# A change to a kernel

A Trainium2 kernel in raw Bass. Each change is traced through the code before it is run; then its result is given, and at the end why.

## The inputs

From the reference program:

~~~python
kernel_name = 'mk_xattn_ffn_d1_seqx_r8_3e4707'
~~~

The reference program's inputs, by name, type and shape:

~~~text
x: float32 [32, 64, 512]
ctx_4096: float32 [32, 64, 512]
pos_BxS2: int32 [32, 64]
mask_BxSxS2_ik0: int32 [32, 64, 64]
L0_xattn_Wq: float32 [512, 4096]
L0_xattn_Wk: float32 [512, 1024]
L0_xattn_Wv: float32 [512, 1024]
L0_xattn_Wo: float32 [4096, 512]
L0_ffn_weight: float32 [512, 512]
L0_ffn_bias: float32 [512]
L0_ffn_gate_w: float32 [8, 512]
L0_ffn_in_channel_scale: float32 [8, 512]
L0_ffn_out_channel_scale: float32 [8, 512]
~~~

## The kernel

This version passes the check below. Parts that the changes do not touch are left out, as marked.

~~~python
import concourse.bass as bass
from concourse import mybir
from contextlib import ExitStack
F32 = mybir.dt.float32
F32R = mybir.dt.float32r
I32 = mybir.dt.int32
ALU = mybir.AluOpType
ACT = mybir.ActivationFunctionType
AX = mybir.AxisListType
def attention_ffn(nc, x, ctx_in, pos, mask, wq, wk, wv, wo, ffn_w, ffn_bias, gate_w, in_scale, out_scale,
                  rope, out):
    B, S, E = x.shape
    D = 128
    H, KVH = wq.shape[1] // D, wk.shape[1] // D
    HG = H // KVH
    NE = gate_w.shape[0]
    MAXPOS = rope.shape[0]
    P = 128
    EC = E // P
    QT = 4
    TILES = B * S // P
    PAIRS = TILES // QT
    BT = PAIRS * P
    SLOTS = QT * KVH
    KQ = 1 + HG
    PROJ = KQ + 1
    CH = PROJ + HG
# ... lines 28 to 30 left out
    SCALE = float(D) ** -0.5
# ... lines 32 to 34 left out
    PLACE = [STREAM.index(c) for c in range(CH)]
    assert CH % RING == 0 and PROJ % WRING == 0 and BT == 512 and 2 * S == P and KVH == TJ + PAIRS + 2
# ... lines 37 to 44 left out
    with stack:
        def sb(name, shape, dt=F32):
            return stack.enter_context(nc.sbuf_tensor(name, shape, dt))
        def sem(name):
            return stack.enter_context(nc.semaphore(name))
        xT_hi, xT_lo = (sb(n, [P, EC, 2 * BT], F32R) for n in ("xT_hi", "xT_lo"))
        cT_hi, cT_lo = (sb(n, [P, EC, 2 * BT], F32R) for n in ("cT_hi", "cT_lo"))
        acc = sb("acc", [P, 2 * PAIRS, E])
        cosT, sinT = sb("cosT", [P, 2 * BT]), sb("sinT", [P, 2 * BT])
        w_hi, w_lo = (sb(n, [P, WRING, EC, P], F32R) for n in ("w_hi", "w_lo"))
        wo_hi, wo_lo = (sb(n, [P, HG, E], F32R) for n in ("wo_hi", "wo_lo"))
        raw = sb("raw", [P, RING, E])
# ... lines 57 to 70 stand in the diff
        srec = sb("srec", [P, 2, 4])
        c_tile, x_tile, f_tile, fT = (sb(n, [P, E]) for n in ("c_tile", "x_tile", "f_tile", "fT"))
        rows = sb("rows", [P, 2 * P])
        pos_i = sb("pos_i", [P, TILES], I32)
        pos_f, pos_w = sb("pos_f", [P, TILES]), sb("pos_w", [P, TILES])
        pos_one, pos_first = sb("pos_one", [P, 1], I32), sb("pos_first", [P, PAIRS], I32)
        s_stat, s_mv = sb("s_stat", [P, PAIRS, 6]), sb("s_mv", [P, PAIRS, 2])
        s_var, s_rstd = sb("s_var", [P, PAIRS]), sb("s_rstd", [P, PAIRS])
        half = sb("half", [P, PAIRS])
        x_stat, f_stat = sb("x_stat", [P, 6]), sb("f_stat", [P, 6])
        x_mv, f_mv = sb("x_mv", [P, 2]), sb("f_mv", [P, 2])
        x_var, f_var = sb("x_var", [P, 1]), sb("f_var", [P, 1])
        x_rstd, f_rstd = sb("x_rstd", [P, 1]), sb("f_rstd", [P, 1])
        gateT = sb("gateT", [P, EC, NE])
        sgnT = sb("sgnT", [P, EC, E], F32R)
        in_sc, out_sc = sb("in_sc", [P, E], F32R), sb("out_sc", [P, E], F32R)
        route, routeT = sb("route", [P, P]), sb("routeT", [P, P], F32R)
        rexp = sb("rexp", [P, NE])
        rmax, rsum, rrec = sb("rmax", [P, 1]), sb("rsum", [P, 1]), sb("rrec", [P, 1])
        bias_b = sb("bias_b", [P, E])
        y = sb("y", [P, E])
# ... lines 92 to 98 stand in the diff
        C_BANK, X_BANK = [aux, sc_ps, tr_ps, o_ps[0]], [chunk[0], chunk[2], o_ps[1], aux]
        ROWS_BANK, SGN_BANK, GATE_BANK = [sc_ps, tr_ps], [sc_ps, tr_ps, o_ps[0], aux], o_ps[1]
        x_first = [x_tile, f_tile, fT, y]
        class FfnBuffers:
            def __init__(self, stat, mv, var, rstd, bank, tile, tile_T, route, routeT, rexp, rmax, rsum, rrec, xs_hi, xs_lo, y):
                self.stat, self.mv, self.var, self.rstd = stat, mv, var, rstd
                self.bank, self.tile, self.tile_T = bank, tile, tile_T
                self.route, self.routeT, self.rexp = route, routeT, rexp
                self.rmax, self.rsum, self.rrec = rmax, rsum, rrec
                self.xs_hi, self.xs_lo, self.y = xs_hi, xs_lo, y
        in_slot = FfnBuffers(f_stat[:, :], f_mv[:, :], f_var[:, :], f_rstd[:, :], aux[:, :], f_tile[:, :], fT[:, :], route[:, :], routeT[:, :], rexp[:, :],
# ... lines 110 to 117 stand in the diff
        PROJ_BANK = [1, 2, 0, 1, 2, 1]
        raw_in = [sem(f"raw_in{r}") for r in range(RING)]
        x_in, c_in, rows_in, mask_in, res_in = (sem(n) for n in ("x_in", "c_in", "rows_in", "mask_in", "res_in"))
        pos_in, gate_in, fw_in, sc_in, bias_in = (sem(n) for n in ("pos_in", "gate_in", "fw_in", "sc_in", "bias_in"))
        out_done = sem("out_done")
        c_first_in, x_first_in = ([sem(f"{n}{p}") for p in range(PAIRS)] for n in ("c_first_in", "x_first_in"))
        pos_first_ok, rows_first_in, route_ok = sem("pos_first_ok"), sem("rows_first_in"), sem("route_ok")
        waits_passed, ident_ok, zeros_ok, consts = (sem(n) for n in ("waits_passed", "ident_ok", "zeros_ok", "consts"))
        pos1, pos2, gate_tr, gate_ok = (sem(n) for n in ("pos1", "pos2", "gate_tr", "gate_ok"))
        fw_neg, fw_sgn, fw_tr, fw_ok, sc_hi, sc_lo = (sem(n) for n in ("fw_neg", "fw_sgn", "fw_tr", "fw_ok", "sc_hi", "sc_lo"))
# ... lines 128 to 137 stand in the diff
        x_tr, x_hi, x_lo, c_tr, c_hi, c_lo = (sem(n) for n in ("x_tr", "x_hi", "x_lo", "c_tr", "c_hi", "c_lo"))
        f_st1, f_st2, f_st3, f_st4, fn_ok = (sem(n) for n in ("f_st1", "f_st2", "f_st3", "f_st4", "fn_ok"))
        fn_tr, fn_T, lg_done, rm_ok, re_ok, rr_ok = (sem(n) for n in ("fn_tr", "fn_T", "lg_done", "rm_ok", "re_ok", "rr_ok"))
        rt_ok, rt_tr, rt_hi, rt_lo = (sem(n) for n in ("rt_ok", "rt_tr", "rt_hi", "rt_lo"))
        isc_done, xs_ok, xs_h, xs_l, osc_done, osc_ok = (sem(n) for n in ("isc_done", "xs_ok", "xs_h", "xs_l", "osc_done", "osc_ok"))
        f_done, biased, y_mul, y_ok = (sem(n) for n in ("f_done", "biased", "y_mul", "y_ok"))
        LAST_STEPS = 8
        block = stack.enter_context(nc.Block())
        class Slot:
            def __init__(self, q, g, ffn, intake):
                self.q, self.g = q, g
# ... lines 149 to 152 left out
                self.attn = n is None or 1 <= n <= SLOTS
                self.wo = n is None or n >= 2
                self.first_attn, self.first_proj = n == 1, n == 0
# ... lines 156 to 158 left out
                side = q % 2
                self.side = side
                self.wo_side = side if not isinstance(g, int) or g >= 2 else 1 - side
                self.new_mask = isinstance(g, int) and g == 0 and (n is None or 0 < n < SLOTS)
        def last_tile(p):
            return TILES - PAIRS + p, PAIRS + p, at_end[p]
        def run_slots(eng, slot, last_step):
            quarter(eng, slot, 0, False, True)
            with eng.Fori(1, QT - 1) as q:
                quarter(eng, slot, q, True, True)
            quarter(eng, slot, QT - 1, True, False)
# ... lines 170 to 176 stand in the diff
            slot(Slot(q, 0, False, False))
            slot(Slot(q, 1, False, False))
            with eng.Fori(TJ, TJ + PAIRS) as g:
                slot(Slot(q, g, has_ffn, has_intake))
            with eng.Fori(TJ + PAIRS, KVH) as g:
                slot(Slot(q, g, False, False))
        def jobs_of(s):
            i = s.g - TJ
            t = ((s.q + 1) * PAIRS + i, (1 - s.side) * PAIRS + i)
            f = ((s.q - 1) * PAIRS + i, (1 - s.side) * PAIRS + i)
            return t, f
        def one(tile):
            return slice(tile, tile + 1) if isinstance(tile, int) else bass.ds(tile, 1)
        def span(start, n):
            return slice(start, start + n) if isinstance(start, int) else bass.ds(start, n)
        def row(buffer, tile):
            return buffer[:, one(tile), :].rearrange("p a n -> p (a n)")
        def row_of(dram, t):
            return dram[bass.ds(t, 1)].rearrange("a p n -> (a p) n")
        def by_chunk(bank):
# ... lines 197 to 202 stand in the diff
        @block.sync
        def _(sp):
            def load_tile(t):
                sp.wait_ge(c_tr, t)
                sp.dma_start(c_tile[:, :], row_of(ctx_t, t)).then_inc(c_in, 16)
                sp.wait_ge(x_tr, t)
                sp.dma_start(x_tile[:, :], row_of(x_t, t)).then_inc(x_in, 16)
            def load_weights(s):
                for n in range(CH):
                    if s.first_proj and n == RING:
                        load_constants()
# ... lines 214 to 218 left out
                    if not (s.first_proj and n < RING):
                        sp.wait_ge(wsplit_lo, s.U * CH + n - RING + 1)
                    if c < PROJ:
                        src = (wk_c[:, :, bass.ts(grp, D)] if c == 0 else
                               wv_c[:, :, bass.ts(grp, D)] if c == PROJ - 1 else
                               wq_c[:, :, bass.ts(grp * HG + (c - 1), D)])
                        sp.dma_start(raw[:, r, :].rearrange("p (c n) -> p c n", n=P), src).then_inc(raw_in[r], 16)
                    else:
                        sp.dma_start(raw[:, r, :], wo[bass.ts(grp * HG + (c - PROJ), D), :]).then_inc(raw_in[r], 16)
            def load_mask(q):
                for h in range(2):
                    sp.dma_start(msk[h * S:(h + 1) * S, :, :].rearrange("s n (b t) -> s n b t", b=2),
                                 mask_t[bass.ds(q * PAIRS, PAIRS)].rearrange("n s b t -> s n b t")).then_inc(mask_in, 16)
            def load_constants():
                load_mask(0)
                sp.dma_start(fw, ffn_w.rearrange("(c p) n -> p c n", p=P)).then_inc(fw_in, 16)
                sp.wait_ge(zeros_ok, 4)
                sp.dma_start(gate_raw[0:NE, :], gate_w).then_inc(gate_in, 16)
                for k in range(3):
                    sp.dma_start(in_raw[32 * k:32 * k + NE, :], in_scale).then_inc(sc_in, 16)
                    sp.dma_start(out_raw[32 * k:32 * k + NE, :], out_scale).then_inc(sc_in, 16)
                sp.dma_start(bias_b[:, :], ffn_bias.rearrange("(a n) -> a n", a=1).to_broadcast([P, E])).then_inc(bias_in, 16)
            def slot(s):
# ... lines 242 to 250 left out
                if s.number == SLOTS:
                    for h in range(HG):
                        n = s.U * CH + h
                        sp.wait_ge(wsplit_lo, n - RING + 1)
                        sp.dma_start(raw[:, n % RING, :], wo[bass.ts((KVH - 1) * HG + h, D), :]).then_inc(raw_in[n % RING], 16)
# ... lines 256 to 258 left out
                sp.dma_start(c_first[:, p, :], row_of(ctx_t, p)).then_inc(c_first_in[p], 16)
            run_slots(sp, slot, lambda s, step, p: None)
        @block.gpsimd
        def _(pool):
            def gather_rows(dst, positions):
                return nc.gpsimd.indirect_dma_start(dst, None, rope, bass.IndirectOffsetOnAxis(ap=positions, axis=0))
            nc.gpsimd.memset(ident[:, :], 0.0).then_inc(ident_ok, 1)
            pool.wait_ge(ident_ok, 1)
            nc.gpsimd.affine_select(out=ident[:, :], in_=ident[:, :], compare_op=ALU.not_equal, fill=1.0,
                                    base=0, pattern=[[-1, P]], channel_multiplier=1).then_inc(ident_ok, 1)
            nc.gpsimd.memset(half[:, :], -0.5).then_inc(consts, 1)
# ... lines 270 to 276 stand in the diff
            nc.gpsimd.tensor_tensor(s_rstd[:, :], s_var[:, :], half[:, :], ALU.pow).then_inc(x_st4, PAIRS)
            def split_lo(s, n):
                c = STREAM[n] if s.proj else PROJ + n
                pool.wait_ge(wsplit_hi, s.U * CH + n + 1)
                if c < PROJ:
                    hi, lo = flat(w_hi[:, c % WRING, :, :]), flat(w_lo[:, c % WRING, :, :])
                else:
                    hi, lo = wo_hi[:, c - PROJ, :], wo_lo[:, c - PROJ, :]
                nc.gpsimd.tensor_tensor(lo, raw[:, n % RING, :], hi.bitcast(F32), ALU.subtract).then_inc(wsplit_lo, 1)
            def gather(t):
# ... lines 287 to 303 left out
            def slot(s):
                t, f = jobs_of(s) if s.ffn or s.intake else (None, None)
                if s.intake:
                    gather(t[0])
                    x_root(t[0])
                if s.ffn:
                    f_root(f[0], in_slot)
                if s.proj:
                    for n in range(3):
                        split_lo(s, n)
# ... lines 314 to 320 stand in the diff
                    nc.gpsimd.memset(scores[:, :, :], MASKED).then_inc(fill_ok, 1)
# ... lines 322 to 329 stand in the diff
                    pool.wait_ge(bias_in, 16)
                if s.new_mask:
                    wait_alone(pool, shifted, s.U * PAIRS)
                    nc.gpsimd.memset(scores[:, :, :], MASKED).then_inc(fill_ok, 1)
                if s.number == SLOTS:
                    for n in range(HG):
                        split_lo(s, n)
            def last_step(s, step, p):
                f, place, b = last_tile(p)
                if step == 0 and p == 0:
                    wait_alone(pool, roped, SLOTS * KQ)
                    nc.gpsimd.memset(swp[:, 0, :], 0.0).then_inc(route_ok, 1)
# ... lines 342 to 351 left out
        def _(act):
            def copy(dst, src):
                return nc.scalar.activation(dst, src, ACT.Copy)
            def split_hi(s, n):
                c = STREAM[n] if s.proj else PROJ + n
                r = n % RING
                act.wait_ge(raw_in[r], 16 * ((CH // RING) * s.U + n // RING + 1))
                if c < PROJ:
                    if not (s.first_proj and c < WRING):
                        act.wait_ge(proj_done, s.U * PROJ + c - WRING + 1)
                    hi = flat(w_hi[:, c % WRING, :, :])
                else:
                    if s.wo:
                        act.wait_ge(outproj_done, (s.U - 1) * PAIRS)
                    hi = wo_hi[:, c - PROJ, :]
                copy(hi, raw[:, r, :]).then_inc(wsplit_hi, 1)
            def v_in_rows(s):
# ... lines 369 to 385 stand in the diff
                    act.wait_ge(outproj_done, (s.U - 2) * PAIRS + p + 1)
                copy(oT_hi[:, p, :, :].rearrange("p h (b s) -> p b h s", b=2),
                     o_ps[p % 2][:, :].rearrange("p (b h s) -> p b h s", b=2, h=HG)).then_inc(o_hi, 1)
            def swap(s, j):
                bank = chunk[PROJ_BANK[j]]
                act.wait_ge(proj_done, s.U * PROJ + j + 1)
                if j >= 2:
                    act.wait_ge(roped, s.U * KQ + j - 1)
                elif not s.first_proj:
                    act.wait_ge(roped, s.U * KQ - j)
                b = swp[:, j % 2, :]
                copy(b[0:D // 2, :], bank[D // 2:D, :])
                copy(b[D // 2:D, :], bank[0:D // 2, :]).then_inc(swapped, 1)
            def v_out(s):
                act.wait_ge(proj_done, (s.U + 1) * PROJ)
                if s.first_proj:
                    act.wait_ge(sc_lo, 2)
                else:
                    act.wait_ge(v_tr, s.U)
                copy(vT[:, :], chunk[PROJ_BANK[PROJ - 1]][:, :]).then_inc(vT_ok, 1)
            def c_split(t, place):
                act.wait_ge(c_tr, t + 1)
                copy(cT_hi[:, :, span(place * P, P)], by_chunk(aux)).then_inc(c_hi, 1)
            def rope_tables(t, place):
                act.wait_ge(rows_tr, t + 1)
                copy(cosT[:, span(place * P, P)], aux[:, 0:P])
                copy(sinT[:, span(place * P, P)], aux[:, P:2 * P]).then_inc(rope_ok, 1)
            def x_split(t, place):
                act.wait_ge(x_tr, t + 1)
                copy(xT_hi[:, :, span(place * P, P)], by_chunk(aux)).then_inc(x_hi, 1)
            def f_transposed(f, b):
                act.wait_ge(fn_tr, f + 1)
                copy(b.tile_T, b.bank).then_inc(fn_T, 1)
            def router_exp(f, b):
                act.wait_ge(rm_ok, f + 1)
                nc.scalar.activation(b.rexp, b.bank[:, 0:NE], ACT.Exp, bias=b.rmax, accum_out=b.rsum).then_inc(re_ok, 1)
            def route_hi(f, b):
                act.wait_ge(rt_tr, f + 1)
                copy(b.routeT, b.bank[:, 0:P]).then_inc(rt_hi, 1)
            def xs_split(f, b):
                act.wait_ge(xs_ok, f + 1)
                copy(b.xs_hi, b.tile_T).then_inc(xs_h, 1)
            def out_scales(f, b):
# ... lines 429 to 431 left out
                copy(b.y, b.bank).then_inc(osc_ok, 1)
# ... lines 433 to 437 left out
            def slot(s):
                t, f = jobs_of(s) if s.ffn or s.intake else (None, None)
                if s.attn:
                    v_in_rows(s)
                if s.proj and not s.first_proj:
                    split_hi(s, 0)
                    split_hi(s, 1)
                if s.attn:
                    exp_pair(s, 0)
                if s.intake:
                    c_split(*t)
                if s.proj:
                    split_hi(s, 2)
                if s.attn:
                    exp_pair(s, 1)
# ... lines 453 to 464 stand in the diff
                    for n in range(HG):
                        split_hi(s, n)
                if s.ffn:
                    f_transposed(f[0], in_slot)
                if s.proj:
# ... lines 470 to 476 stand in the diff
                if s.proj:
                    split_hi(s, 4)
# ... lines 479 to 485 stand in the diff
                if s.proj:
                    split_hi(s, 6)
                    swap(s, 2)
                    split_hi(s, 7)
                if s.first_proj:
                    ffn_constants()
                if s.attn:
                    out_hi(s, 3)
                if s.ffn:
                    xs_split(f[0], in_slot)
# ... lines 496 to 513 left out
            def ffn_constants():
                act.wait_ge(gate_tr, 1)
                copy(gateT[:, :, :], by_chunk(GATE_BANK)[:, :, 0:NE]).then_inc(gate_ok, 1)
                act.wait_ge(sc_in, 16 * 6)
                copy(in_sc[:, :], in_raw[:, :]).then_inc(sc_hi, 1)
                copy(out_sc[:, :], out_raw).then_inc(sc_hi, 1)
                for c in range(EC):
                    act.wait_ge(fw_tr, c + 1)
                    copy(sgnT[:, c, :], SGN_BANK[c][:, :]).then_inc(fw_ok, 1)
            def first_quarter():
                for p in range(PAIRS):
                    act.wait_ge(c_tr, p + 1)
                    copy(cT_hi[:, :, bass.ts(p, P)], by_chunk(C_BANK[p])).then_inc(c_hi, 1)
                split_hi(first_slot, 0)
                for p in range(PAIRS):
                    act.wait_ge(x_tr, p + 1)
                    copy(xT_hi[:, :, bass.ts(p, P)], by_chunk(X_BANK[p])).then_inc(x_hi, 1)
                split_hi(first_slot, 1)
                for i in range(PAIRS // 2):
                    act.wait_ge(rows_tr, 2 * i + 2)
                    copy(cosT[:, bass.ts(i, 2 * P)], ROWS_BANK[i][:, 0:2 * P])
                    copy(sinT[:, bass.ts(i, 2 * P)], ROWS_BANK[i][:, 2 * P:4 * P]).then_inc(rope_ok, 2)
# ... lines 536 to 543 left out
        def _(dve):
            def lo_of(dst, src, hi):
                return nc.vector.tensor_tensor(dst, src, hi.bitcast(F32), ALU.subtract)
            def add_out(s, p):
                dve.wait_ge(outproj_done, (s.U - 2) * PAIRS + p + 1)
                a = row(acc, s.wo_side * PAIRS + p)
                nc.vector.tensor_tensor(a, chunk[OUT_BANK[p]][:, :], a, ALU.add).then_inc(added, 1)
            def soft_a(s, p):
# ... lines 552 to 562 left out
                sc = scores[:, p, :].rearrange("p (a t) -> p a t", t=S)
                nc.vector.tensor_reduce(mx, sc, AX.X, ALU.max).then_inc(maxed, 1)
                dve.wait_ge(maxed, n + 1)
                if not (s.first_attn and p < 2):
                    dve.wait_ge(probs_tr, n - 1)
                nc.vector.tensor_tensor(probs[:, p % 2, :, :, :].rearrange("p a b t -> p (a b) t"), sc,
                                        mx.unsqueeze(2).to_broadcast([P, 4, S]), ALU.subtract).then_inc(shifted, 1)
            def soft_b(s, p):
                n = (s.U - 1) * PAIRS + p
                e = probs[:, p % 2, :, :, :].rearrange("p a b t -> p (a b) t")
                dve.wait_ge(exped, n + 1)
                nc.vector.tensor_reduce(ssum[:, p % 2, :], e, AX.X, ALU.add).then_inc(summed, 1)
                dve.wait_ge(summed, n + 1)
                nc.vector.reciprocal(srec[:, p % 2, :], ssum[:, p % 2, :]).then_inc(recd, 1)
# ... lines 577 to 588 stand in the diff
                      o_ps[p % 2][:, :].rearrange("p (b h s) -> p b h s", b=2, h=HG),
                      oT_hi[:, p, :, :].rearrange("p h (b s) -> p b h s", b=2)).then_inc(o_lo, 1)
            def rotate(s, j):
# ... lines 592 to 610 stand in the diff
                dve.wait_ge(rows_tr, t)
                nc.vector.tensor_scalar(pos_one[:, :], pos_f[:, one(t)], 0.0, float(MAXPOS - 1), ALU.max, ALU.min).then_inc(pos_ok, 1)
            def tile_stats(src, stat, mv, var, st1, st2, st3, n):
                nc.vector.bn_stats(stat, src).then_inc(st1, 1)
                wait_alone(dve, st1, n + 1)
                nc.vector.bn_aggr(mv, stat).then_inc(st2, 1)
                dve.wait_ge(st2, n + 1)
                nc.vector.tensor_scalar(var, mv[:, 1:2], EPS, None, ALU.add).then_inc(st3, 1)
            def x_stats(t):
                dve.wait_ge(x_in, 16 * (t - PAIRS + 1))
                tile_stats(x_tile[:, :], x_stat[:, :], x_mv[:, :], x_var[:, :], x_st1, x_st2, x_st3, t)
            def x_norm(t):
                dve.wait_ge(x_st4, t + 1)
                nc.vector.tensor_scalar(x_tile[:, :], x_tile[:, :], x_mv[:, 0:1], x_rstd[:, :],
                                        ALU.subtract, ALU.mult).then_inc(xn_ok, 1)
            def c_lo_split(t, place):
                dve.wait_ge(c_hi, t + 1)
                lo_of(cT_lo[:, :, span(place * P, P)], by_chunk(aux), cT_hi[:, :, span(place * P, P)]).then_inc(c_lo, 1)
            def x_lo_split(t, place):
                dve.wait_ge(x_hi, t + 1)
                lo_of(xT_lo[:, :, span(place * P, P)], by_chunk(aux), xT_hi[:, :, span(place * P, P)]).then_inc(x_lo, 1)
            def f_stats(f, place, b):
                tile_stats(row(acc, place), b.stat, b.mv, b.var, f_st1, f_st2, f_st3, f)
            def f_norm(f, place, b):
                dve.wait_ge(f_st4, f + 1)
                nc.vector.tensor_scalar(b.tile, row(acc, place), b.mv[:, 0:1], b.rstd,
                                        ALU.subtract, ALU.mult).then_inc(fn_ok, 1)
            def router_max(f, b):
                dve.wait_ge(lg_done, f + 1)
                nc.vector.tensor_reduce(b.rmax, b.bank[:, 0:NE], AX.X, ALU.max, negate=True).then_inc(rm_ok, 1)
            def routing(f, b):
# ... lines 642 to 644 left out
                nc.vector.tensor_scalar(b.route[:, 0:96].rearrange("p (a n) -> p a n", n=32)[:, :, 0:NE],
                                        b.rexp.unsqueeze(1).to_broadcast([P, 3, NE]), b.rrec, None,
                                        ALU.mult).then_inc(rt_ok, 1)
            def route_lo(f, b):
                dve.wait_ge(rt_hi, f + 1)
                lo_of(b.routeT[64:96, :], b.bank[64:96, 0:P], b.routeT[64:96, :]).then_inc(rt_lo, 1)
            def scale_in(f, b):
                dve.wait_ge(isc_done, f + 1)
                nc.vector.tensor_tensor(b.tile_T, b.bank, b.tile_T, ALU.mult).then_inc(xs_ok, 1)
            def finish(f, b):
                dve.wait_ge(f_done, f + 1)
                dve.wait_ge(osc_ok, f + 1)
                nc.vector.tensor_tensor(b.y, b.bank, b.y, ALU.mult).then_inc(y_mul, 1)
            def slot(s):
                t, f = jobs_of(s) if s.ffn or s.intake else (None, None)
                if s.intake:
                    pick_positions(t[0])
                    x_stats(t[0])
                if s.ffn:
                    dve.wait_ge(added, s.q * KVH * PAIRS)
# ... lines 665 to 670 stand in the diff
                    soft_a(s, 0)
                if s.ffn:
                    f_norm(*f, in_slot)
                if s.intake:
                    c_lo_split(*t)
                if s.wo:
                    add_out(s, 1)
                if s.attn:
                    soft_b(s, 0)
                    soft_a(s, 1)
                if s.wo:
                    add_out(s, 2)
# ... lines 683 to 689 stand in the diff
                    add_out(s, 3)
# ... lines 691 to 700 stand in the diff
                    rotate(s, 0)
                if s.attn:
                    out_lo(s, 1)
                if s.ffn:
# ... lines 705 to 711 stand in the diff
                    out_lo(s, 2)
                if s.ffn:
                    route_lo(f[0], in_slot)
                if s.proj:
                    rotate(s, 2)
                if s.first_proj:
                    scales_lo()
                if s.ffn:
                    scale_in(f[0], in_slot)
                if s.attn:
                    out_lo(s, 3)
# ... lines 723 to 748 left out
            def first_positions():
# ... lines 750 to 752 left out
                nc.vector.tensor_scalar(pos_w[:, :], pos_f[:, :], 0.0, float(MAXPOS), ALU.is_lt, ALU.mult).then_inc(pos2, 1)
# ... lines 754 to 759 left out
            def first_quarter():
                for p in range(PAIRS):
# ... lines 762 to 764 left out
                    here = bass.ts(p, P)
                    lo_of(cT_lo[:, :, here], by_chunk(C_BANK[p]), cT_hi[:, :, here]).then_inc(c_lo, 1)
                for p in range(PAIRS):
                    dve.wait_ge(x_st1, p + 1)
                    nc.vector.bn_aggr(s_mv[:, p, :], s_stat[:, p, :]).then_inc(x_st2, 1)
                dve.wait_ge(x_st2, PAIRS)
                nc.vector.tensor_scalar(s_var[:, :].unsqueeze(2), s_mv[:, :, 1:2], EPS, None, ALU.add).then_inc(x_st3, PAIRS)
                dve.wait_ge(x_st4, PAIRS)
                for p in range(PAIRS):
                    nc.vector.tensor_scalar(x_first[p][:, :], acc[:, p, :], s_mv[:, p, 0:1], s_rstd[:, p:p + 1],
                                            ALU.subtract, ALU.mult).then_inc(xn_ok, 1)
                for p in range(PAIRS):
                    dve.wait_ge(x_hi, p + 1)
                    here = bass.ts(p, P)
                    lo_of(xT_lo[:, :, here], by_chunk(X_BANK[p]), xT_hi[:, :, here]).then_inc(x_lo, 1)
# ... lines 780 to 790 stand in the diff
                lo_of(in_sc[32:64, :], in_raw[32:64, :], in_sc[32:64, :]).then_inc(sc_lo, 1)
                lo_of(out_sc[32:64, :], out_raw[32:64, :], out_sc[32:64, :]).then_inc(sc_lo, 1)
            first_positions()
            first_quarter()
            run_slots(dve, slot, last_step)
        @block.tensor
        def _(pe):
            def transpose(dst, src):
                return nc.tensor.transpose(dst, src, ident[:, :])
            def transpose_tile(bank, src):
                for c in range(EC):
                    last = transpose(bank[:, bass.ts(c, P)], src[:, bass.ts(c, P)])
                return last
            def split_products(bank, operands):
                last, n = None, len(operands)
                for i, (a_hi, a_lo, b_hi, b_lo) in enumerate(operands):
                    nc.tensor.matmul(bank, a_hi, b_hi, start=i == 0, stop=False)
                    nc.tensor.matmul(bank, a_hi, b_lo, start=False, stop=False)
                    last = nc.tensor.matmul(bank, a_lo, b_hi, start=False, stop=i == n - 1)
                return last
            def out_proj(s, p):
# ... lines 812 to 816 left out
                elif p == 0:
                    pe.wait_ge(cos_done, (s.U - 1) * KQ + 3)
                elif p == 1:
                    pe.wait_ge(vT_ok, s.U)
                else:
                    pe.wait_ge(cos_done, (s.U - 1) * KQ + 5)
                if p == 0:
                    pe.wait_ge(wsplit_lo, SLOTS * CH + HG if s.after_last else s.U * CH)
                pe.wait_ge(o_lo, n + 1)
                split_products(chunk[OUT_BANK[p]][:, :],
                               [(oT_hi[:, p, h, :], oT_lo[:, p, h, :], wo_hi[:, h, :], wo_lo[:, h, :])
                                for h in range(HG)]).then_inc(outproj_done, 1)
# ... lines 829 to 836 stand in the diff
            def scores_of(s, p):
                n = (s.U - 1) * PAIRS + p
                pe.wait_ge(roped, s.U * KQ)
                if not (s.first_attn and p == 0):
                    pe.wait_ge(masked, n)
                for hp in range(HG // 2):
                    for b in range(2):
                        at = 2 * p + b
                        last = nc.tensor.matmul(sc_ps[:, bass.ts(2 * hp + b, S)], qT[:, hp, bass.ts(at, P)],
                                                kT[:, bass.ts(at, S)], start=True, stop=True)
                last.then_inc(scores_done, 1)
            def probs_T(s, p):
                n = (s.U - 1) * PAIRS + p
                pe.wait_ge(probs_ok, n + 1)
# ... lines 851 to 869 stand in the diff
                if j < 3 and s.wo:
                    pe.wait_ge(added, (s.U - 2) * PAIRS + 2 + j)
                elif j == 0 and not s.first_proj:
                    pe.wait_ge(vT_ok, s.U)
                elif j == 1 and not s.first_proj:
                    pe.wait_ge(cos_done, s.U * KQ)
                elif j == 2 and not s.first_proj:
                    pe.wait_ge(cos_done, (s.U - 1) * KQ + 3)
                elif j >= 3:
                    pe.wait_ge(cos_done, s.U * KQ + [1, 2, 4][j - 3])
                pe.wait_ge(wsplit_lo, s.U * CH + PLACE[j] + 1)
                src_hi, src_lo = (xT_hi, xT_lo) if 0 < j < PROJ - 1 else (cT_hi, cT_lo)
                here = span(s.side * BT, BT)
                split_products(chunk[PROJ_BANK[j]][:, :],
                               [(w_hi[:, j % WRING, c, :], w_lo[:, j % WRING, c, :], src_hi[:, c, here], src_lo[:, c, here])
                                for c in range(EC)]).then_inc(proj_done, 1)
            def t_context(t):
                pe.wait_ge(c_in, 16 * (t - PAIRS + 1))
                transpose_tile(aux, c_tile).then_inc(c_tr, 1)
# ... lines 889 to 902 left out
            def t_logits(f, b):
                pe.wait_ge(fn_T, f + 1)
                for c in range(EC):
                    last = nc.tensor.matmul(b.bank[:, 0:NE], b.tile_T[:, bass.ts(c, P)], gateT[:, c, :],
                                            start=c == 0, stop=c == EC - 1)
                last.then_inc(lg_done, 1)
            def t_route(f, b):
                pe.wait_ge(rt_ok, f + 1)
                transpose(b.bank[:, 0:P], b.route).then_inc(rt_tr, 1)
            def t_in_scales(f, b):
                pe.wait_ge(rt_lo, f + 1)
                for c in range(EC):
                    last = nc.tensor.matmul(b.bank[:, bass.ts(c, P)], in_sc[:, bass.ts(c, P)], b.routeT,
# ... lines 916 to 920 left out
            def t_product(f, b):
                pe.wait_ge(osc_ok, f + 1)
                pe.wait_ge(xs_l, f + 1)
                for c in range(EC):
                    nc.tensor.matmul(b.bank, b.xs_hi[:, bass.ts(c, P)], sgnT[:, c, :], start=c == 0, stop=False)
                    last = nc.tensor.matmul(b.bank, b.xs_lo[:, bass.ts(c, P)], sgnT[:, c, :],
                                            start=False, stop=c == EC - 1)
                last.then_inc(f_done, 1)
            def slot(s):
                if s.number == 1:
                    pe.wait_ge(gate_ok, 1)
                    pe.wait_ge(fw_ok, EC)
# ... lines 933 to 936 left out
                if s.attn:
# ... lines 938 to 943 left out
                if s.attn:
# ... lines 945 to 949 left out
                if s.attn:
# ... lines 951 to 956 left out
                if s.attn:
# ... lines 958 to 964 left out
                if s.attn:
# ... lines 966 to 971 left out
                if s.attn:
# ... lines 973 to 978 left out
                if s.first_proj:
                    ffn_constants()
                if s.attn:
# ... lines 982 to 1000 left out
            def first_quarter():
# ... lines 1002 to 1011 left out
                for p in range(PAIRS):
# ... lines 1013 to 1015 left out
                    transpose(bank[:, bass.ts(i, P)], rows_first[:, p, 0:P])
                    transpose(bank[:, bass.ts(2 + i, P)], rows_first[:, p, P:2 * P]).then_inc(rows_tr, 1)
            def ffn_constants():
# ... lines 1019 to 1021 left out
                transpose_tile(GATE_BANK, gate_raw).then_inc(gate_tr, 1)
                pe.wait_ge(fw_sgn, EC)
                for c in range(EC):
                    for o in range(EC):
                        last = transpose(SGN_BANK[c][:, bass.ts(o, P)], fw[:, o, bass.ts(c, P)])
# ... lines 1027 to 1050 left out
~~~

## The check

Each version is built for the chip and then run in the instruction-level simulator with its race detector on. The run must end, and the outputs must be finite and agree with the reference within bounds. A version can fail by a data race, a semaphore race, a deadlock, NaN or inf, wrong values, a read of memory that it has not written, or a refusal by the build. The simulator fills memory that was never written with NaN and refuses most reads of bytes that still belong to an earlier tile.

## Change 1, to the kernel above

~~~diff
--- before.py
+++ after.py
@@ -57,14 +57,14 @@
         qT = sb("qT", [P, HG // 2, 2 * BT])
         kT = sb("kT", [P, BT])
         vT = sb("vT", [P, BT])
-        v = sb("v", [P, PAIRS, D])
+        v_hi, v_lo = (sb(n, [P, PAIRS, D], F32R) for n in ("v_hi", "v_lo"))
         oT_hi, oT_lo = (sb(n, [P, PAIRS, HG, P], F32R) for n in ("oT_hi", "oT_lo"))
         scores = sb("scores", [P, PAIRS, 2 * P])
         msk = sb("msk", [P, PAIRS, P], I32)
         probs = sb("probs", [P, 2, 2, 2, S])
-        pT = sb("pT", [P, 2, 2, 2 * P])
+        pT_hi, pT_lo = (sb(n, [P, 2, 2 * P], F32R) for n in ("pT_hi", "pT_lo"))
         swp = sb("swp", [P, 2, BT])
-        rot = sb("rot", [P, 2, BT])
+        rot = sb("rot", [P, BT])
         ident = sb("ident", [P, P])
         smax = sb("smax", [P, 2, 4])
         ssum = sb("ssum", [P, 2, 4])
@@ -92,7 +92,7 @@
         xs_hi, xs_lo = sb("xs_hi", [P, E], F32R), sb("xs_lo", [P, E], F32R)
         four_tiles = qT[:, :, :].rearrange("p a (b n) -> p (a b) n", n=E)
         fw, c_first, rows_first = acc[:, PAIRS:2 * PAIRS, :], four_tiles, scores
-        in_raw, out_raw, gate_raw = vT, v[:, :, :].rearrange("p a n -> p (a n)"), c_tile
+        in_raw, out_raw, gate_raw = vT, probs[:, :, :, :, :].rearrange("p k a b t -> p (k a b t)"), c_tile
         chunk = [stack.enter_context(nc.psum_tensor(f"chunk{i}", [P, 512], F32)) for i in range(3)]
         sc_ps, tr_ps, aux = (stack.enter_context(nc.psum_tensor(n, [P, 512], F32)) for n in ("sc_ps", "tr_ps", "aux"))
         o_ps = [stack.enter_context(nc.psum_tensor(f"o_ps{i}", [P, 512], F32)) for i in range(2)]
@@ -110,8 +110,9 @@
                              rmax[:, :], rsum[:, :], rrec[:, :], xs_hi[:, :], xs_lo[:, :], y[:, :])
         at_end = [FfnBuffers(s_stat[:, p, :], s_mv[:, p, :], s_var[:, p:p + 1], s_rstd[:, p:p + 1],
                              [aux, sc_ps, tr_ps, o_ps[0]][p][:, :], raw[:, p, :], four_tiles[:, p, :],
-                             swp[:, 0, bass.ts(p, P)], cT_hi[:, p, 0:P], rot[:, 0, 32 * p:32 * p + NE],
-                             rot[:, 1, 4 * p:4 * p + 1], rot[:, 1, 4 * p + 1:4 * p + 2], rot[:, 1, 4 * p + 2:4 * p + 3],
+                             swp[:, 0, bass.ts(p, P)], cT_hi[:, p, 0:P], rot[:, 32 * p:32 * p + NE],
+                             rot[:, P + 4 * p:P + 4 * p + 1], rot[:, P + 4 * p + 1:P + 4 * p + 2],
+                             rot[:, P + 4 * p + 2:P + 4 * p + 3],
                              xT_hi[:, p, 0:E], xT_lo[:, p, 0:E],
                              (cosT if p < 2 else sinT)[:, bass.ts(p % 2, E)]) for p in range(PAIRS)]
         OUT_BANK = [0, 1, 2, 0]
@@ -128,10 +129,10 @@
         wsplit_hi, wsplit_lo = sem("wsplit_hi"), sem("wsplit_lo")
         proj_done, outproj_done = sem("proj_done"), sem("outproj_done")
         swapped, cos_done, sin_done, roped = sem("swapped"), sem("cos_done"), sem("sin_done"), sem("roped")
-        vT_ok, v_tr, v_ok = sem("vT_ok"), sem("v_tr"), sem("v_ok")
+        vT_ok, v_tr, v_h, v_ok = sem("vT_ok"), sem("v_tr"), sem("v_h"), sem("v_ok")
         scores_done, masked, maxed, shifted = sem("scores_done"), sem("masked"), sem("maxed"), sem("shifted")
         exped, summed, recd, probs_ok = sem("exped"), sem("summed"), sem("recd"), sem("probs_ok")
-        probs_tr, pT_a, pT_b = sem("probs_tr"), sem("pT_a"), sem("pT_b")
+        probs_tr, pT_h, pT_l = sem("probs_tr"), sem("pT_h"), sem("pT_l")
         pv_done, o_hi, o_lo, added, fill_ok = (sem(n) for n in ("pv_done", "o_hi", "o_lo", "added", "fill_ok"))
         pos_ok, rows_tr, rope_ok = sem("pos_ok"), sem("rows_tr"), sem("rope_ok")
         x_st1, x_st2, x_st3, x_st4, xn_ok = (sem(n) for n in ("x_st1", "x_st2", "x_st3", "x_st4", "xn_ok"))
@@ -170,7 +171,7 @@
             slot(Slot(QT, 0, False, False))
             last_slot = Slot(QT, 1, False, False)
             for turn in range(PAIRS + LAST_STEPS - 1):
-                for p in range(PAIRS):
+                for p in reversed(range(PAIRS)):
                     if 0 <= turn - p < LAST_STEPS:
                         last_step(last_slot, turn - p, p)
         def quarter(eng, slot, q, has_ffn, has_intake):
@@ -197,6 +198,8 @@
             return bank[:, :].rearrange("p (c n) -> p c n", n=P)
         def flat(ap):
             return ap.rearrange("p c n -> p (c n)")
+        def flat2(buffer):
+            return buffer[:, :, :].rearrange("p b n -> p (b n)")
         def wait_alone(eng, semaphore, count):
             eng.wait_ge(semaphore, count)
             eng.sem_inc(waits_passed, 1)
@@ -270,7 +273,7 @@
             wait_alone(pool, pos_first_ok, 1)
             for p in range(PAIRS):
                 gather_rows(rows_first[:, p, :], pos_first[:, p:p + 1]).then_inc(rows_first_in, 16)
-            for zeros in (gate_raw[:, :], in_raw[:, :], out_raw, route[:, :], pT[:, :, :, :]):
+            for zeros in (gate_raw[:, :], in_raw[:, :], out_raw, route[:, :], pT_hi[:, :, :].bitcast(F32), pT_lo[:, :, :].bitcast(F32)):
                 nc.gpsimd.memset(zeros, 0.0).then_inc(zeros_ok, 1)
             pool.wait_ge(consts, 1)
             pool.wait_ge(x_st3, PAIRS)
@@ -314,7 +317,7 @@
                 if s.ffn:
                     add_bias(*f)
                 if s.proj:
-                    for n in range(3, 8):
+                    for n in range(3, 7):
                         split_lo(s, n)
                 if s.first_proj:
                     wait_alone(pool, rows_tr, PAIRS)
@@ -322,8 +325,8 @@
                 if s.ffn:
                     xs_lo_split(f[0], in_slot)
                 if s.proj:
-                    split_lo(s, 8)
-                    split_lo(s, 9)
+                    for n in range(7, CH):
+                        split_lo(s, n)
                 if s.ffn:
                     add_residual(*f, in_slot)
                 if s.number == 1:
@@ -369,17 +372,18 @@
                 act.wait_ge(v_tr, s.U)
                 if not s.first_attn:
                     act.wait_ge(pv_done, (s.U - 1) * PAIRS)
-                copy(v[:, :, :].rearrange("p a n -> p (a n)"), tr_ps[:, :]).then_inc(v_ok, 1)
+                copy(flat2(v_hi), tr_ps[:, :]).then_inc(v_h, 1)
             def exp_pair(s, p):
                 act.wait_ge(shifted, (s.U - 1) * PAIRS + p + 1)
                 e = probs[:, p % 2, :, :, :].rearrange("p a b t -> p (a b t)")
                 nc.scalar.activation(e, e, ACT.Exp, scale=SCALE).then_inc(exped, 1)
-            def pT_first(s, p):
+            def pT_hi_split(s, p):
                 n = (s.U - 1) * PAIRS + p
                 act.wait_ge(probs_tr, n + 1)
-                if not (s.first_attn and p < 2):
-                    act.wait_ge(pv_done, n - 1)
-                copy(pT[0:S, p % 2, 0, :], tr_ps[0:S, 0:2 * P]).then_inc(pT_a, 1)
+                if not (s.first_attn and p == 0):
+                    act.wait_ge(pv_done, n)
+                copy(pT_hi[0:S, 0, :], tr_ps[0:S, 0:2 * P])
+                copy(pT_hi[S:P, 1, :], tr_ps[S:P, 0:2 * P]).then_inc(pT_h, 1)
             def out_hi(s, p):
                 act.wait_ge(pv_done, (s.U - 1) * PAIRS + p + 1)
                 if not s.first_attn:
@@ -453,12 +457,12 @@
                 if s.intake:
                     rope_tables(*t)
                 if s.attn:
-                    pT_first(s, 0)
+                    pT_hi_split(s, 0)
                     exp_pair(s, 2)
                 if s.intake:
                     x_split(*t)
                 if s.attn:
-                    pT_first(s, 1)
+                    pT_hi_split(s, 1)
                     exp_pair(s, 3)
                     out_hi(s, 0)
                 if s.number == SLOTS:
@@ -470,7 +474,7 @@
                     swap(s, 0)
                     split_hi(s, 3)
                 if s.attn:
-                    pT_first(s, 2)
+                    pT_hi_split(s, 2)
                     out_hi(s, 1)
                 if s.ffn:
                     router_exp(f[0], in_slot)
@@ -479,7 +483,7 @@
                     swap(s, 1)
                     split_hi(s, 5)
                 if s.attn:
-                    pT_first(s, 3)
+                    pT_hi_split(s, 3)
                     out_hi(s, 2)
                 if s.ffn:
                     route_hi(f[0], in_slot)
@@ -577,12 +581,14 @@
                 dve.wait_ge(recd, n + 1)
                 nc.vector.tensor_tensor(e, e, srec[:, p % 2, :].unsqueeze(2).to_broadcast([P, 4, S]),
                                         ALU.mult).then_inc(probs_ok, 1)
-            def pT_second(s, p):
-                n = (s.U - 1) * PAIRS + p
-                dve.wait_ge(probs_tr, n + 1)
-                if not (s.first_attn and p < 2):
-                    dve.wait_ge(pv_done, n - 1)
-                nc.vector.tensor_copy(pT[S:P, p % 2, 1, :], tr_ps[S:P, 0:2 * P]).then_inc(pT_b, 1)
+            def v_lo_split(s):
+                dve.wait_ge(v_h, s.U)
+                lo_of(flat2(v_lo), tr_ps[:, :],
+                      flat2(v_hi)).then_inc(v_ok, 1)
+            def pT_lo_split(s, p):
+                dve.wait_ge(pT_h, (s.U - 1) * PAIRS + p + 1)
+                lo_of(pT_lo[0:S, 0, :], tr_ps[0:S, 0:2 * P], pT_hi[0:S, 0, :])
+                lo_of(pT_lo[S:P, 1, :], tr_ps[S:P, 0:2 * P], pT_hi[S:P, 1, :]).then_inc(pT_l, 1)
             def out_lo(s, p):
                 dve.wait_ge(o_hi, (s.U - 1) * PAIRS + p + 1)
                 lo_of(oT_lo[:, p, :, :].rearrange("p h (b s) -> p b h s", b=2),
@@ -592,19 +598,23 @@
                 n = s.U * KQ + j
                 k = j % 2
                 here = span(s.side * BT, BT)
+                if s.first_proj and j == 0:
+                    dve.wait_ge(fw_sgn, EC)
+                else:
+                    dve.wait_ge(roped, n)
                 dve.wait_ge(swapped, n + 1)
-                nc.vector.tensor_tensor(rot[:, k, :], chunk[PROJ_BANK[j]][:, :], cosT[:, here], ALU.mult).then_inc(cos_done, 1)
+                nc.vector.tensor_tensor(rot[:, :], chunk[PROJ_BANK[j]][:, :], cosT[:, here], ALU.mult).then_inc(cos_done, 1)
                 nc.vector.tensor_tensor(swp[:, k, :], swp[:, k, :], sinT[:, here], ALU.mult).then_inc(sin_done, 1)
                 if s.attn and j == 0:
                     dve.wait_ge(scores_done, s.U * PAIRS)
                 dve.wait_ge(cos_done, n + 1)
                 dve.wait_ge(sin_done, n + 1)
                 if j == 0:
-                    dst, a, b = kT[:, :], rot[:, k, :], swp[:, k, :]
+                    dst, a, b = kT[:, :], rot[:, :], swp[:, k, :]
                 else:
                     h = j - 1
                     dst = qT[:, h // 2, :].rearrange("p (b a s) -> p b a s", a=2, s=S)[:, :, h % 2, :]
-                    a = rot[:, k, :].rearrange("p (b s) -> p b s", s=S)
+                    a = rot[:, :].rearrange("p (b s) -> p b s", s=S)
                     b = swp[:, k, :].rearrange("p (b s) -> p b s", s=S)
                 nc.vector.tensor_tensor(dst, a, b, ALU.add).then_inc(roped, 1)
             def pick_positions(t):
@@ -665,6 +675,8 @@
                     f_stats(*f, in_slot)
                 if s.wo:
                     add_out(s, 0)
+                if s.attn:
+                    v_lo_split(s)
                 if s.intake:
                     x_norm(t[0])
                 if s.attn:
@@ -683,7 +695,7 @@
                 if s.attn:
                     soft_b(s, 1)
                     soft_a(s, 2)
-                    pT_second(s, 0)
+                    pT_lo_split(s, 0)
                 if s.intake:
                     x_lo_split(*t)
                 if s.wo:
@@ -691,10 +703,10 @@
                 if s.attn:
                     soft_b(s, 2)
                     soft_a(s, 3)
-                    pT_second(s, 1)
+                    pT_lo_split(s, 1)
                     soft_b(s, 3)
                     out_lo(s, 0)
-                    pT_second(s, 2)
+                    pT_lo_split(s, 2)
                 if s.first_proj:
                     ffn_constants()
                 if s.proj:
@@ -705,7 +717,7 @@
                     router_max(f[0], in_slot)
                     routing(f[0], in_slot)
                 if s.attn:
-                    pT_second(s, 3)
+                    pT_lo_split(s, 3)
                 if s.proj:
                     rotate(s, 1)
                 if s.attn:
@@ -780,11 +792,11 @@
             def ffn_constants():
                 dve.wait_ge(fw_in, 16)
                 for c in range(EC):
-                    if c >= 2:
-                        dve.wait_ge(fw_sgn, c - 1)
-                    nc.vector.tensor_scalar(rot[:, c % 2, :], fw[:, c, :], 0.0, None, ALU.is_lt).then_inc(fw_neg, 1)
+                    if c > 0:
+                        dve.wait_ge(fw_sgn, c)
+                    nc.vector.tensor_scalar(rot[:, :], fw[:, c, :], 0.0, None, ALU.is_lt).then_inc(fw_neg, 1)
                     dve.wait_ge(fw_neg, c + 1)
-                    nc.vector.scalar_tensor_tensor(fw[:, c, :], fw[:, c, :], 0.0, rot[:, c % 2, :],
+                    nc.vector.scalar_tensor_tensor(fw[:, c, :], fw[:, c, :], 0.0, rot[:, :],
                                                    ALU.is_gt, ALU.subtract).then_inc(fw_sgn, 1)
             def scales_lo():
                 dve.wait_ge(sc_hi, 2)
@@ -829,8 +841,7 @@
             def v_rows(s):
                 pe.wait_ge(vT_ok, s.U)
                 if not s.first_attn:
-                    pe.wait_ge(pT_a, (s.U - 1) * PAIRS)
-                    pe.wait_ge(pT_b, (s.U - 1) * PAIRS)
+                    pe.wait_ge(pT_l, (s.U - 1) * PAIRS)
                 for p in range(PAIRS):
                     last = transpose(tr_ps[:, bass.ts(p, D)], vT[:, bass.ts(p, P)])
                 last.then_inc(v_tr, 1)
@@ -851,19 +862,16 @@
                 if p == 0:
                     pe.wait_ge(v_ok, s.U)
                 else:
-                    pe.wait_ge(pT_a, n)
-                    pe.wait_ge(pT_b, n)
+                    pe.wait_ge(pT_l, n)
                 for hp in range(2):
                     last = transpose(tr_ps[:, bass.ts(hp, P)], probs[:, p % 2, hp, :, :].rearrange("p b t -> p (b t)"))
                 last.then_inc(probs_tr, 1)
             def values(s, p):
                 n = (s.U - 1) * PAIRS + p
-                pe.wait_ge(pT_a, n + 1)
-                pe.wait_ge(pT_b, n + 1)
+                pe.wait_ge(pT_l, n + 1)
                 if not (s.first_attn and p < 2):
                     pe.wait_ge(o_lo, n - 1)
-                nc.tensor.matmul(o_ps[p % 2][:, :], v[:, p, :], pT[:, p % 2, :, :].rearrange("p b n -> p (b n)"),
-                                 start=True, stop=True).then_inc(pv_done, 1)
+                split_products(o_ps[p % 2][:, :], [(v_hi[:, p, :], v_lo[:, p, :], flat2(pT_hi), flat2(pT_lo))]).then_inc(pv_done, 1)
             def project(s, j):
                 if s.first_proj and j < 2:
                     pe.wait_ge(c_lo if j == 0 else x_lo, PAIRS)
~~~

### Trace

1. Hunks in order.
- `v` becomes `v_hi, v_lo`. `pT` becomes single-buffered `pT_hi, pT_lo`. `rot` loses one of its two halves.
- `out_raw` moves from `v` to `probs`. The `at_end` views of `rot` are re-indexed.
- Semaphores `v_h, pT_h, pT_l` arrive, and `pT_a, pT_b` leave.
- The last-step loop over `p` is reversed, and `flat2` is added.
- The zeros list now holds six memsets.
- Pool's `split_lo` ranges become 3..6 and 7..CH-1.
- ACT gets `v_h` and `pT_hi_split`. DVE gets `v_lo_split`, `pT_lo_split`, a `rotate` wait and a new `ffn_constants` wait.
- PE's waits move to `pT_l`, and `values` uses `split_products`.

2. Space and shapes. `BT == 512`, `2*S == P` and `PAIRS = BT/P` give S=64 and PAIRS=4. `v` was 2048 bytes per partition and the pair is 4096. `pT` was 2·2·256·4 = 4096, and two buffers of 2·256·4 = 2048 make 4096. `rot` goes from 4096 to 2048. The net change is 0. `probs` flattened is 2·2·2·64 = 512 elements, which matches `out_sc`'s width as `v` did.

3. Does `out_raw` in `probs` clash with the softmax? The memset is third in the list and sync waits `zeros_ok` 4 before the scale DMAs. ACT waits `sc_in` 96, copies `out_sc` and raises `sc_hi`. DVE `scales_lo` waits `sc_hi` 2 and reads `out_raw[32:64]` in slot 0. The first write of `probs` is `soft_a` in slot 1 on DVE, behind `scales_lo` through waits: ACT's `v_out` waits `sc_lo` 2 and raises `vT_ok`, PE's `v_rows` waits that before the scores, and `soft_a` waits `scores_done`; and that read already followed ACT's copy. It closes there.

4. Are the zero halves of `pT_hi/pT_lo` ready? Both memsets precede `s_rstd ... .then_inc(x_st4, PAIRS)` on Pool. DVE waits `x_st4` PAIRS before the `xn_ok` increments, then x transposes and `x_hi` follow, so ACT and PE come later. The two memsets cover the whole buffers. Later writes touch only `[0:S, 0]` and `[S:P, 1]`, so the other halves stay zero. Sync's wait of 4 still covers the first four memsets. A possible wait on 5 in left-out PE lines is not visible, but the chain above orders the sixth memset as well.

5. V path. `v_in_rows` waits `v_tr` U and, after the first, `pv_done` (U-1)·4, so all earlier readers of both halves are finished. `v_lo_split` waits `v_h` U, reads `tr_ps` and raises `v_ok`. `probs_T(0)` waits `v_ok` U before overwriting `tr_ps`, so ACT's and DVE's reads are both finished. `v_rows` of the next slot waits `pT_l` (U-1)·4. The subtraction has one PSUM input and an SBUF output, which the Trainium skill's PSUM page allows on VectorE.

6. pT path, U=1. For p=0, ACT waits `probs_tr` 1, makes two copies and raises `pT_h` to 1. DVE waits 1, makes two subtractions and raises `pT_l` to 1. `values(0)` waits `pT_l` 1. For p=1, `pT_hi_split` waits `probs_tr` 2 and `pv_done` 1, so the single buffer is free. For p=3 it waits `pv_done` 3. For U=2, p=0, n=4, it waits `pv_done` 4. ScalarE and VectorE no longer read `tr_ps` together. PE's next transpose waits `pT_l` n. The unmarked first instruction of each pair precedes the marked one on a strict FIFO engine.

7. Do the new waits close a cycle? ACT runs exp0, exp1, hi0, exp2, hi1, exp3, out_hi0, swap0, hi2, out_hi1, swap1, hi3. DVE runs a0, b0, a1, b1, a2, lo0, b2, a3, lo1, b3, out_lo0, lo2, rotate0, lo3.
- hi1 needs `values(0)`, which needs lo0, which needs hi0 and a2. a2 needs `probs_tr` 1 and scores, and neither needs hi1.
- lo2 now needs hi2, behind swap0 and so behind `project(0)`. For j=0 that waits `added` from `add_out(1)` at most, earlier on DVE.
- hi3 sits behind swap1. `project(1)` waits `added` from `add_out(2)`, also earlier. hi3 also needs `values(2)`, which lo2 feeds before rotate0.
- The order of `values(0)` and `probs_T(2)` on PE is in left-out lines. Nothing printed puts them the wrong way round.

8. `values`. The three products are `v_hi·pT_hi`, `v_hi·pT_lo` and `v_lo·pT_hi`, with start on the first and stop on the last. All operands are F32R, 128 by 128 against 128 by 512, and the output is one bank. `o_ps` reuse waits `o_lo` n-1 as before. The dropped lo·lo term is small.

9. `rot` single. In `ffn_constants` trip 0 writes `rot`; trip c waits `fw_sgn` c, so the reader of trip c-1 is done. The first `rotate` waits `fw_sgn` EC. Every other waits `roped` n: U=0, j=1 waits 1, and U=1, j=0 waits 5, exactly the finished rotations. `swp` keeps two halves. The end views use columns 0..127 for `rexp` and 128..142 for the scalars, disjoint. Their first writer in the tail is DVE's `rmax` after all rotations, and ACT follows `rm_ok`.

10. Pool's `split_lo(7)` now follows `xs_lo_split`. Could this stall a projection? That step depends on ACT `xs_split`, issued after `split_hi(7)`, `swap(2)` and `out_hi(3)`, and on PE's scale matmuls through `xs_ok`. The raw ring is not the blocker. `raw[:, p, :]` with p up to 3 and `CH % RING == 0` (CH=10 with HG=4) make RING 5 or 10. At RING 5, `split_hi(7)` needs `wsplit_lo` 3 in the slot, and loads 8 and 9 need 4 and 5, all from the first Pool groups. A projection with PLACE 7 would wait for it. `STREAM` and the PE slot order are left out, so this stays open without evidence of a cycle.

11. Reversed `p`. At turn 0 only p=0 runs, and at turn 3 the order is (0,3), (1,2), (2,1), (3,0). For any one step, p still ascends over turns, so counts of the form `f + 1` are met in order. All engines share the loop through `run_slots`. The `at_end` banks and tiles differ per p. It closes.

12. Weighing. The riskiest new access is the overwrite of single-buffered `pT_hi`, closed by `act.wait_ge(pv_done, n)`. The moved `split_lo(7)` is the main remaining doubt, as a hang. No printed line yields a fault, so the forecast is that the version passes.

Verdict before the run: it passes the check (chance of passing: 79 in 100).

### Result

The version passed the check.

## Why change 1 passed

A near version failed with a data race:

~~~text
RaceCondition: Single-core race (core 0)
WRITE(swp) without proper synchronization with prior op WRITE(swp) that updates sc_in to 32, but this WRITE only waited on sc_in >= 0. The prior op is SDMA packets on HWDGE queue of SP (qSPDynamicHW) engines 0,1,2,3,4,5,6,7 (#15 on engine 0).
Prior Instruction I-68 :  SP DMACopy out=[dt.float32@swp_set+512:[[1024, 8], [1, 512]]] in=[dt.float32@in_L0_ffn_out_channel_scale_set:[[512, 8], [1, 512]]] queue=qSPDynamicHW mode=Copy oob_is_err=True cce_op=AluOpType.bypass single_packet=False ant_dge_precooked=True  update:S[sc_in]+=16
[cut]
~~~

From that version to this one:

~~~diff
--- before.py
+++ after.py
@@ -93,5 +93,5 @@
         four_tiles = qT[:, :, :].rearrange("p a (b n) -> p (a b) n", n=E)
         fw, c_first, rows_first = acc[:, PAIRS:2 * PAIRS, :], four_tiles, scores
-        in_raw, out_raw, gate_raw = vT, swp[:, 1, :], c_tile
+        in_raw, out_raw, gate_raw = vT, probs[:, :, :, :, :].rearrange("p k a b t -> p (k a b t)"), c_tile
         chunk = [stack.enter_context(nc.psum_tensor(f"chunk{i}", [P, 512], F32)) for i in range(3)]
         sc_ps, tr_ps, aux = (stack.enter_context(nc.psum_tensor(n, [P, 512], F32)) for n in ("sc_ps", "tr_ps", "aux"))
~~~

The easiest place to break was the borrowed staging space `out_raw`. The old `v` that held it is gone, and a new host must stay untouched until both scale readers finish.

In `probs` it does. Sync waits `zeros_ok` 4 before the DMAs. ACT waits `act.wait_ge(sc_in, 16 * 6)` before its copy, and DVE's `scales_lo` starts with `dve.wait_ge(sc_hi, 2)`. The first softmax write of `probs` is `soft_a` in slot 1, which waits for `scores_done`; those scores follow `vT_ok`, which ACT's `v_out` raises only after it has waited for `sc_lo` 2 from `scales_lo`.

The near version put `out_raw` in `swp[:, 1, :]`. Its message names the DMA into `swp_set+512`, which is half 1, with `sc_in` going to 32: the first `out_scale` load. The other write is likely ACT's `swap(s, 1)` in the first slot, which waits only for `proj_done` and stands before ACT's `ffn_constants`, where `sc_in` is first waited for. That matches "only waited on sc_in >= 0".

The rule comes from the message: a later write must be synchronized, by its own wait or through a chain of waits, with the completion of an earlier DMA that writes the same bytes. The DMA page agrees that only the full completion count shows that the data landed.

The trace in hindsight. The forecast was right. Step 3 decided it for the lines in which the near version differs: it named the memset, the DMAs, both readers and the first later writer of `probs`. Step 6 correctly closes the single `pT_hi` and `pT_lo`. Step 7 leaned on the left-out order of `values(0)` and `probs_T(2)`. Step 10 left `split_lo(7)` open because `STREAM` and the PE slot order are not printed. Step 11 rested partly on left-out bodies of `last_step`. The pass settles in the simulator that none of these hangs or races; it settles nothing about the chip.

To carry over. When staging data loaded by DMA moves into a borrowed buffer, find that buffer's first ordinary writer on every engine, and check that it comes after the last reader of the staged data. Here `swp` is written in the first slot and `probs` only from slot 1.
